# A change to a kernel

A Trainium2 kernel in raw Bass. Each change is traced through the code before it is run; then its result is given, and at the end why.

## The inputs

From the reference program:

~~~python
kernel_name = 'mk_conv_attn_hybrid_d2_conv_nchw256_r4_57004c'
~~~

The reference program's inputs, by name, type and shape:

~~~text
x: float32 [8, 64, 56, 56]
L0_conv_weight: float32 [64, 576]
L1_attn_Wq: float32 [64, 64]
L1_attn_bq: float32 [64]
L1_attn_Wk: float32 [64, 64]
L1_attn_bk: float32 [64]
L1_attn_Wv: float32 [64, 64]
L1_attn_bv: float32 [64]
L1_ffn_gate_w: float32 [64, 16]
L1_ffn_gate_b: float32 [16]
L1_ffn_w1: float32 [16, 64, 128]
L1_ffn_w2: float32 [16, 64, 128]
L1_ffn_w3: float32 [16, 128, 64]
~~~

## The kernel

This version passes the check below. Parts that the changes do not touch are left out, as marked.

~~~python
import concourse.bass as bass
from concourse import mybir
from contextlib import ExitStack
f32 = mybir.dt.float32
f32r = mybir.dt.float32r
i32 = mybir.dt.int32
u32 = mybir.dt.uint32
ALU = mybir.AluOpType
ACT = mybir.ActivationFunctionType
AX = mybir.AxisListType
BATCHES, CHANNELS, SIDE = 8, 64, 56
TOKENS = SIDE * SIDE
ROWS = 8
CHUNK = ROWS * SIDE
CHUNKS = TOKENS // CHUNK
ALL = BATCHES * CHUNKS
TILE = 112
PER = CHUNK // TILE
TILES = TOKENS // TILE
PAD = SIDE + 2
TAPS = 9
EXPERTS, HIDDEN, TOP = 16, 128, 2
SLOTS = 128
SORTED_MOST = TOP * TOKENS // SLOTS + EXPERTS - 1
SLICE = -(-SORTED_MOST // CHUNKS)
PAIRS = SLICE // 2
SORTED_TILES = SLICE * CHUNKS
DIGIT = EXPERTS.bit_length() - 1
LAST_PAIRS = -(-(SORTED_MOST - SLICE * (CHUNKS - 1)) // 2)
ALL_PAIRS = PAIRS * (CHUNKS - 1) + LAST_PAIRS
FX_PARTS = ((0, 3), (3, PAIRS))
# ... lines 32 to 58 stand in the diff
    engine.nop(nofuse=True)
class Link:
    def __init__(self, engine, sem, start):
        self.engine, self.sem, self.start, self.count = engine, sem, start, 0
    def __call__(self, instruction, apart=False):
        instruction.then_inc(self.sem, 1)
        self.count += 1
        (wait_apart if apart else type(self.engine).wait_ge)(self.engine, self.sem, ONE + self.start + self.count)
class At:
# ... lines 68 to 74 left out
    def index(self, stage):
        first = CHUNKS * self.u - LAG[stage] + (self.c if self.static else 1)
        last = first if self.static else first + CHUNKS - 3
        if last < 0:
            return 0
        if first >= ALL:
            return ALL
        return CHUNKS * self.u - LAG[stage] + self.c
    def active(self, stage):
# ... lines 84 to 87 left out
        first = CHUNKS * self.u - LAG[stage] + (self.c if self.static else 1)
        return 0 <= first < ALL
    def batch(self, stage):
        return (CHUNKS * self.u - LAG[stage] + (self.c if self.static else 1)) // CHUNKS
# ... lines 92 to 94 left out
        index = self.index("experts")
# ... lines 96 to 98 left out
    def chunk(self, stage):
        return self.index(stage) - CHUNKS * self.batch(stage)
def iterations(engine, body):
    for u in range(-2, BATCHES + 4):
        if u == -2:
            body(At(u, CHUNKS - 1))
        elif u < BATCHES + 3:
            for c in range(CHUNKS):
                body(At(u, c))
        else:
            body(At(u, 0))
# ... lines 110 to 116 stand in the diff
    out_v = out.rearrange("b c h w -> b c (h w)")
    ctx = ExitStack()
    with ctx:
        def sb(name, shape, dt=f32):
            return ctx.enter_context(nc.sbuf_tensor(name, shape, dt))
        def pb(name, shape, dt=f32):
            return ctx.enter_context(nc.psum_tensor(name, shape, dt))
        ident = sb("ident", [128, 128])
        pair_mean = sb("pair_mean", [128, 128])
        before = sb("before", [TILE, TILE])
# ... lines 127 to 132 left out
        not_first = sb("not_first", [TILE, EXPERTS * TILES])
        raw_w = sb("raw_w", [128, TAPS * CHANNELS])
        raw_a = sb("raw_a", [CHANNELS, 3, CHANNELS])
        wT = sb("wT", [128, TAPS, 128], f32r)
        wq_a = sb("wq_a", [CHANNELS, 2, CHANNELS])
        wk_a = sb("wk_a", [CHANNELS, 2, CHANNELS])
        wv_a = sb("wv_a", [CHANNELS, 2, CHANNELS])
# ... lines 140 to 147 stand in the diff
        x_st = sb("x_st", [128, CHUNK])
        gn_stats = sb("gn_stats", [128, CHUNKS, 6])
        gn_mv = sb("gn_mv", [128, 2])
        gn_mean, gn_d, gn_q, gn_e, gn_var, gn_rstd, gn_bias = [
# ... lines 152 to 160 left out
        ln2_s = sb("ln2_s", [TILE, 4, PER])
        ln_c = sb("ln_c", [TILE, PER, CHANNELS])
        ln2_c = sb("ln2_c", [TILE, PER, CHANNELS])
# ... lines 164 to 167 left out
        q_a = sb("q_a", [128, 2, CHUNK], f32r)
        q_b = sb("q_b", [128, 2, CHUNK], f32r)
        prob = [sb(f"prob{i}", [TILE, CHUNK]) for i in range(PROBS)]
        max_part = sb("max_part", [TILE, PER, CHUNKS])
        max_neg = sb("max_neg", [TILE, PER])
# ... lines 173 to 180 stand in the diff
        top8_i = sb("top8_i", [TILE, PER, 8], u32)
        top_f = sb("top_f", [TILE, PER, TOP])
        pick1 = sb("pick1", [TILE, EXPERTS, TILES])
        pick2 = sb("pick2", [TILE, EXPERTS, TILES])
# ... lines 185 to 187 left out
        picks = sb("picks", [TILE, EXPERTS, TILES])
        in_tile = sb("in_tile", [TILE, EXPERTS, TILES])
        upto = sb("upto", [TILE, EXPERTS, TILES])
        total_i = sb("total_i", [TILE, EXPERTS], i32)
        padded = sb("padded", [TILE, EXPERTS])
        run_end = sb("run_end", [TILE, EXPERTS])
        run_start = sb("run_start", [TILE, EXPERTS])
        tile_expert_f = sb("tile_expert_f", [TILE, SORTED_TILES])
        digit = sb("digit", [TILE, SLICE])
        digits = sb("digits", [TILE, CHUNKS, SLICE])
        code_f = sb("code_f", [TILE, CHUNKS, 2])
# ... lines 199 to 219 stand in the diff
        t_out = sb("t_out", [TILE, PER, 128])
        out_s = sb("out_s", [CHANNELS, CHUNK])
        ps_s = [pb(f"ps_s{i}", [128, 512]) for i in range(2)]
        ps_m = [pb(f"ps_m{i}", [128, 512]) for i in range(2)]
        ps_o = pb("ps_o", [128, 512])
        ps_x = pb("ps_x", [128, 512])
        ps_y = pb("ps_y", [128, 512])
        ps_z = pb("ps_z", [128, 512])
        started = ctx.enter_context(nc.semaphore("started"))
        names = """weights_in w12_in w_twice wt_done wt_ready w_link aug_link aug_ready qk_prod_done qk_hi_ready qk_ready consts pool_chain
            w12_link w12_ready image_in w3_in x_st_in stats_done gn_link gn_mean_ready gn_mean_done gn_dev_ready gn_var_done
            gn_var_ready gn_rstd_ready gn_scale_ready xh_in xg_ready xg_hi_ready xg_lo_ready border_ready
            conv_done xconv_ready tt_done tok_ready ln_link ln_var ln_rstd xn_link xn_ready xt_done
# ... lines 233 to 242 stand in the diff
        def cols(c):
            return bass.ds(c * CHUNK, CHUNK)
        def tiles(c):
            return bass.ds(c * PER, PER)
        def wide(ap, shape):
            return ap.to_broadcast(shape)
# ... lines 249 to 253 left out
        def _(sp):
            sp.wait_ge(started, 1)
            for half in range(2):
                for c in range(CHUNKS):
                    sp.dma_start(first_image[c][64 * half:64 * half + 64, :], x_v[0, :, c * CHUNK:(c + 1) * CHUNK])\
                        .then_inc(s["image_in"], 16)
            for half in range(2):
                sp.dma_start(raw_w[64 * half:64 * half + 64, :], conv_w).then_inc(s["weights_in"], 16)
            for m, w in enumerate((wq, wk, wv)):
                sp.dma_start(raw_a[:, m, :], w).then_inc(s["weights_in"], 16)
            for to, bias in ((wq_a[:, 0, 0:1], bq), (wk_a[:, 1, 0:1], bk), (wv_a[:, 0, 0:1], bv), (wv_a[:, 1, 0:1], bv)):
# ... lines 265 to 271 stand in the diff
                    sp.dma_start(xh[64 * half:64 * half + 64, rows, :].rearrange("p h w -> p (h w)"),
                                 x_v[b, :, bass.ds(first * SIDE, (rows.stop - rows.start) * SIDE)])\
                        .then_inc(s["xh_in"], 16)
            def load_slice(at, part):
                nxt = At(at.next_u, at.next_c) if at.static else None
                active, b, c, count = (at.active("experts"), at.batch("experts"), at.chunk("experts") + 1, PAIRS) \
                    if nxt is None else \
                    (nxt.active("experts"), nxt.batch("experts"), nxt.chunk("experts"), nxt.pair_count())
                first, last = FX_PARTS[part]
                if active and first < count:
                    if part == 0:
                        wait_apart(sp, s["scattered"], ZEROS + (b + 1) * (16 * TOP * TILES))
# ... lines 284 to 293 stand in the diff
                sp.dma_start(out_v[at.batch("combine"), :, cols(at.chunk("combine"))], out_s[:]).then_inc(s["stored"], 16)
            def body(at, following=None):
                if at.active("stats") and at.u > -2:
                    n = at.n + 2 * CHUNKS
                    wait_apart(sp, s["stats_done"], ONE + n)
                    for half in range(2):
                        sp.dma_start(x_st[64 * half:64 * half + 64, :], x_v[at.u + 2, :, cols(at.c)])\
                            .then_inc(s["x_st_in"], 16)
                if at.active("combine"):
                    k = at.index("combine")
                    wait_apart(sp, s["c_ready"], ONE + k)
                    sp.dma_start(tc[:].rearrange("p a c -> p (a c)"),
                                 kept[bass.ds(k, 1)].rearrange("a p c -> (a p) c")).then_inc(s["tc_in"], 16)
                if at.u == -2:
                    sp.wait_ge(s["stats_done"], ONE + CHUNKS)
                    sp.dma_start(w3s[:], w3.rearrange("e h c -> h e c")).then_inc(s["w3_in"], 16)
                    load_halo(0, 0, 0, slice(1, ROWS + 2), 0)
                if at.u == -1:
                    for pair in [at.c, at.c + 1] if at.static and at.c == CHUNKS - 1 else [at.c]:
                        wait_apart(sp, s["w12_ready"], ONE + pair)
                        for half in range(2):
                            for m, w in enumerate((w1, w2)):
                                sp.dma_start((th, up)[m][64 * half:64 * half + 64],
                                             w[bass.ds(pair * 2, 2)].rearrange("e c h -> c e h")).then_inc(s["w12_in"], 16)
                if at.active("post"):
                    r = at.index("post")
                    wait_apart(sp, s["o_used"], ONE + r + 1)
                    sp.dma_start(kept[bass.ds(r, 1)].rearrange("a p c -> (a p) c"),
                                 t_now[:].rearrange("p a c -> p (a c)")).then_inc(s["t_out_dma"], 16)
                if at.active("pre") and following is not None:
                    b, c, rows = following
# ... lines 325 to 331 left out
                if at.active("experts"):
                    many = 2 * at.pair_count()
                    wait_apart(sp, s["fy_ready"], ONE + at.pairs_before() + at.pair_count())
                    if at.batch("experts") >= 2:
                        wait_apart(sp, s["gathered"], ZEROS + (at.batch("experts") - 1) * (16 * TOP * TILES))
                    sp.dma_start(sorted_y[at.batch("experts") % 2][bass.ds(at.chunk("experts") * (SLICE * SLOTS), many * SLOTS)]
                                 .rearrange("(t p) c -> p t c", p=SLOTS), fy[:, 0:many, :]).then_inc(s["fy_out"], 16)
# ... lines 339 to 350 left out
            sp.wait_ge(s["stored"], ONE + 16 * ALL)
        @block.gpsimd
        def _(pool):
# ... lines 354 to 359 left out
            chain = Link(pool, s["pool_chain"], 0)
# ... lines 361 to 380 left out
            chain(g.memset(not_first[:], 1.0))
            chain(g.memset(not_first[:].rearrange("p (e t) -> p e t", t=TILES)[:, :, 0:1], 0.0))
            for part in (xg_hi, xg_lo):
                chain(g.memset(part[:].bitcast(f32), 0.0))
            for p in range(2):
                chain(g.memset(v_s[p][:, :, 0:1], 1.0))
            chain(g.memset(xn[:, :, :, 0:1].bitcast(f32), 1.0))
            chain(g.memset(wq_a[:, 1, 0:1], 0.0))
            chain(g.memset(wk_a[:, 0, 0:1], 0.0))
# ... lines 390 to 433 stand in the diff
            def norm2(at):
# ... lines 435 to 441 stand in the diff
                    wait_apart(pool, s["gn_var_ready"], ONE + at.u + 3)
                    g.tensor_tensor(gn_rstd[:], gn_var[:], minus_half[:, 0:1], ALU.pow).then_inc(s["gn_rstd_ready"], 1)
            iterations(pool, body)
        @block.scalar
        def _(act):
            a = nc.scalar
            act.wait_ge(started, 1)
            def normed(at):
                n, rows = at.index("pre"), halo(at)
                act.wait_ge(s["gn_scale_ready"], ONE + at.batch("pre") + 1)
# ... lines 452 to 455 left out
            def hold(at):
                wait_apart(act, s["o_used"], ONE + at.n)
                a.activation(tok_held[:], tok[:, tiles(at.c), :], ACT.Copy).then_inc(s["held"], 1)
            def tokens(at):
                n = at.index("pre")
                if at.attends:
                    act.wait_ge(s["held"], ONE + at.n + 1)
# ... lines 463 to 466 left out
            def turned(at):
                n = at.index("pre")
                act.wait_ge(s["xt_done"], ONE + n + 1)
                a.activation(k_a[at.batch("pre") % 2][:, cols(at.c)], ps_y[:, 0:CHUNK], ACT.Copy).then_inc(s["k_ready"], 1)
            def turned2(at):
                r = at.index("post")
                act.wait_ge(s["r_t_done"], ONE + r + 1)
                act.wait_ge(s["logit_done"], ONE + r)
                a.activation(xn2T[:], ps_y[:, 0:CHUNK], ACT.Copy).then_inc(s["r_t_ready"], 1)
            def gate_exp(at):
                r = at.index("post")
                act.wait_ge(s["gate_d_ready"], ONE + r + 1)
                act.wait_ge(s["gate_ready"], ONE + r)
                a.activation(gate_e[:], gate_d[:], ACT.Exp).then_inc(s["gate_e_ready"], 1)
            def combined(at):
                k = at.index("combine")
                act.wait_ge(s["c_t_done"], ONE + k + 1)
                act.wait_ge(s["stored"], ONE + k * 16)
                a.activation(out_s[:], ps_y[0:CHANNELS, 0:CHUNK], ACT.Copy).then_inc(s["out_ready"], 1)
            def expert(at, name, pair):
                f = at.pairs_before() + pair
# ... lines 488 to 494 stand in the diff
                    a.activation(th[:], ps_x[:].rearrange("p (t m h) -> p t m h", t=2, m=2)[:, :, 0, :],
                                 ACT.Tanh, scale=0.5).then_inc(s["th_ready"], 1)
                elif name == "turn":
                    act.wait_ge(s["ht_done"], ONE + f + 1)
                    act.wait_ge(s["y_done"], ONE + f)
                    a.activation(hidT[:], (ps_z if at.attends else ps_m[0])[:, 0:2 * SLOTS], ACT.Copy).then_inc(s["ht_ready"], 1)
                elif name == "down":
                    act.wait_ge(s["y_done"], ONE + f + 1)
                    if pair == 0:
                        act.wait_ge(s["fy_out"], ONE + at.index("experts") * 16)
                    a.activation(fy[:, 2 * pair:2 * pair + 2, :],
                                 (ps_x if at.attends else ps_m[1])[:, 0:2 * CHANNELS].rearrange("p (t c) -> p t c", c=CHANNELS),
                                 ACT.Copy, scale=0.5).then_inc(s["fy_ready"], 1)
# ... lines 508 to 517 left out
            def body(at):
                for i in range(TILES):
                    if at.attends:
                        act.wait_ge(s["s_done"], ONE + at.n * TILES + (i + 1))
                        a.activation(prob[(at.n * TILES + i) % PROBS][:], ps_s[i % 2][0:TILE, 0:CHUNK], ACT.Exp).then_inc(s["p_ready"], 1)
                    if i == Z_AFTER and at.active("post"):
                        act.wait_ge(s["pv_done"], ONE + at.index("post") * TILES + TILES)
                        act.wait_ge(s["outp_done"], ONE + at.index("post"))
                        a.activation(z_s[:], ps_o[:, 0:CHUNK], ACT.Copy).then_inc(s["z_ready"], 1)
# ... lines 527 to 537 left out
                    next_queries(0)
                    next_shift(0)
            iterations(act, body)
        @block.vector
# ... lines 542 to 548 stand in the diff
            hi = k_a[0][:, 0:512]
            minus = lambda m, many: raw_a[:, m, 0:1].to_broadcast([CHANNELS, many])
            for twin in range(2):
                v.tensor_tensor(wq_a[:, twin, KEYS], raw_a[:, 0, KEYS], minus(0, CHANNELS - 1), ALU.subtract)
                v.tensor_tensor(wk_a[:, twin, KEYS], raw_a[:, 1, KEYS], minus(1, CHANNELS - 1), ALU.subtract)
                last = v.tensor_tensor(wv_a[:, twin, KEYS], raw_a[:, 2, KEYS], minus(2, CHANNELS - 1), ALU.subtract)
            last.then_inc(s["aug_ready"], 1)
            for g in range(3):
# ... lines 557 to 561 left out
                many = min(4, TAPS - 4 * g)
                to = wT[:, 4 * g:4 * g + many, :].rearrange("p a b -> p (a b)")
                v.tensor_copy(to[0:64, :], ps_x[0:64, 0:128 * many])
                v.tensor_copy(hi[64:128, 0:128 * many], ps_x[64:128, 0:128 * many]).then_inc(s["w_link"], 1)
                dve.wait_ge(s["w_link"], ONE + g + 1)
                v.tensor_tensor(to[64:128, :], ps_x[64:128, 0:128 * many], hi[64:128, 0:128 * many].bitcast(f32),
                                ALU.subtract).then_inc(s["wt_ready"], 1)
                dve.wait_ge(s["wt_ready"], ONE + g + 1)
            dve.wait_ge(s["qk_prod_done"], ONE + 1)
            v.tensor_copy(w_out[:, 0:CHANNELS], ps_y[:, 128:128 + CHANNELS])
            v.tensor_scalar(qk_hi[:], ps_y[:, 0:128], 0.125, None, ALU.mult).then_inc(s["qk_hi_ready"], 1)
            dve.wait_ge(s["qk_hi_ready"], ONE + 1)
            v.scalar_tensor_tensor(out=qk_lo[:], in0=ps_y[:, 0:128], scalar=0.125, in1=qk_hi[:].bitcast(f32),
                                   op0=ALU.mult, op1=ALU.subtract).then_inc(s["qk_ready"], 1)
# ... lines 576 to 590 stand in the diff
                link(v.tensor_reduce(ln_s[:, 0, :], source, AX.X, ALU.add))
                link(v.tensor_scalar(ln_s[:, 1, :], ln_s[:, 0, :], 1.0 / CHANNELS, None, ALU.mult))
                link(v.tensor_tensor(ln_c[:], source, ln_s[:, 1, :].unsqueeze(2).to_broadcast([TILE, PER, CHANNELS]),
                                     ALU.subtract))
                link(v.tensor_tensor(ln_q[:], ln_c[:], ln_c[:], ALU.mult))
                link(v.tensor_reduce(ln_s[:, 1, :], ln_q[:], AX.X, ALU.add))
                v.tensor_scalar(ln_s[:, 2, :], ln_s[:, 1, :], 1.0 / CHANNELS, LN_EPS, ALU.mult, ALU.add)\
                    .then_inc(s[var_sem], 1)
            def stats(at):
                n = at.n + 2 * CHUNKS
                if at.u == -2:
                    dve.wait_ge(s["image_in"], ONE + CHUNKS * 32)
                    for c in range(CHUNKS):
                        v.bn_stats(gn_stats[:, c, :], first_image[c]).then_inc(s["stats_done"], 1)
                else:
                    dve.wait_ge(s["x_st_in"], ONE + (n - CHUNKS + 1) * 32)
                    v.bn_stats(gn_stats[:, bass.ds(at.c, 1), :].rearrange("p a b -> p (a b)"), x_st[:]).then_inc(s["stats_done"], 1)
# ... lines 608 to 621 left out
            def scale(b):
                link = Link(dve, s["gn_link"], b * 4 + 3)
                dve.wait_ge(s["gn_var_done"], ONE + b + 1)
                v.tensor_scalar(gn_var[:], ps_y[:, 1:2], GN_EPS, None, ALU.add).then_inc(s["gn_var_ready"], 1)
                dve.wait_ge(s["gn_rstd_ready"], ONE + b + 1)
                link(v.tensor_tensor(gn_q[:], gn_mean[:], gn_rstd[:], ALU.mult))
                v.tensor_scalar(gn_bias[:], gn_q[:], -1.0, None, ALU.mult).then_inc(s["gn_scale_ready"], 1)
            def normed(at):
                n, rows = at.index("pre"), halo(at)
# ... lines 631 to 633 left out
                v.tensor_copy(xg_hi[inner], xg_f[:, rows, :]).then_inc(s["xg_hi_ready"], 1)
# ... lines 635 to 649 left out
            def norm1(at):
# ... lines 651 to 653 left out
            def apply1(at):
# ... lines 655 to 670 left out
            def reduces(n, which):
                for m in which:
                    dve.wait_ge(s["max_done"], ONE + n * TILES + (m + 1))
                    v.tensor_reduce(max_part[:, m % PER, m // PER:m // PER + 1],
                                    ps_m[m % 2][0:TILE, 0:CHUNK], AX.X, ALU.max).then_inc(s["max_red"], 1)
# ... lines 676 to 679 left out
            def attended(at):
# ... lines 681 to 683 left out
                dve.wait_ge(s["held"], ONE + r + 1)
                o = ps_y[0:TILE, 0:PER * OCOLS].rearrange("p (t c) -> p t c", c=OCOLS)
                v.reciprocal(row_inv[:], o[:, :, CHANNELS]).then_inc(s["o_link"], 1)
                dve.wait_ge(s["o_link"], ONE + r + 1)
                for j in range(PER):
                    last = v.scalar_tensor_tensor(
                        out=t_now[:, j, :], in0=o[:, j, 0:CHANNELS], scalar=row_inv[:, j:j + 1],
# ... lines 691 to 700 stand in the diff
                layer_norm(Link(dve, s["ln2_link"], r * 5), t_now[:], "r_var", ln2_c, ln2_s)
# ... lines 702 to 713 stand in the diff
                link = Link(dve, s["r_link"], r * 4)
                v.tensor_tensor(logit[:], ps_y[0:TILE, 0:PER * EXPERTS].rearrange("p (t e) -> p t e", e=EXPERTS),
                                gate_bb[:].unsqueeze(1).to_broadcast([TILE, PER, EXPERTS]), ALU.add)\
                    .then_inc(s["logit_used"], 1)
                wait_apart(dve, s["logit_used"], ONE + r + 1)
# ... lines 719 to 723 left out
                v.tensor_tensor(gate_d[:], top8[:, :, 1], top8[:, :, 0], ALU.subtract).then_inc(s["gate_d_ready"], 1)
# ... lines 725 to 731 left out
            def gates_of(at):
                r, b, here = at.index("post"), at.batch("post"), tiles(at.chunk("post"))
                link = Link(dve, s["gates_link"], r * 2)
                dve.wait_ge(s["gate_e_ready"], ONE + r + 1)
# ... lines 736 to 743 left out
            def route_total(b, link):
                dve.wait_ge(s["total_done"], ONE + b + 1)
                v.tensor_copy(flat3(in_tile), ps_y[0:TILE, 0:EXPERTS * TILES]).then_inc(s["total_ready"], 1)
                dve.wait_ge(s["total_ready"], ONE + b + 1)
            def route_rank(b, link):
# ... lines 749 to 752 left out
                v.tensor_tensor(flat3(upto), flat3(upto), ps_y[0:TILE, 0:EXPERTS * TILES], ALU.add).then_inc(s["rank_ready"], 1)
# ... lines 754 to 765 left out
            def route_slots(b, link):
                v.tensor_copy(slot[:, b % 4, :, :], slot_f[:]).then_inc(s["slots_ready"], 1)
                dve.wait_ge(s["slots_ready"], ONE + b + 1)
            def route_experts(b, link, part):
# ... lines 770 to 775 left out
                if part == 4:
                    link(v.tensor_scalar(tile_expert_f[:], tile_expert_f[:], float(EXPERTS - 1), None, ALU.min))
                    link(v.tensor_tensor(digits[:], tile_expert_f[:].rearrange("p (a b) -> p a b", b=SLICE),
                                         digit[:].unsqueeze(1).to_broadcast([TILE, CHUNKS, SLICE]), ALU.mult))
                    for m, (first, last) in enumerate(FX_PARTS):
                        one = v.tensor_reduce(code_f[:, :, m], digits[:, :, 2 * first:2 * last], AX.X, ALU.add)
                    link(one)
                    v.tensor_copy(codes[:, b % 4, :, :], code_f[:]).then_inc(s["experts_ready"], 1)
            ROUTE = {15: route_total, 16: route_rank, 17: route_runs, 18: route_start, 19: lambda b, l: route_slot(b, l, 0),
                     20: lambda b, l: route_slot(b, l, 1), 21: route_slots,
                     **{22 + k: (lambda b, l, k=k: route_experts(b, l, k)) for k in range(5)}}
# ... lines 787 to 797 stand in the diff
                                           op0=ALU.add, op1=ALU.mult).then_inc(s["f_link"], 1)
                    dve.wait_ge(s["f_link"], ONE + f + 1)
                    dve.wait_ge(s["ht_done"], ONE + f)
                    v.tensor_tensor(hid[:], up[:], both[:, :, 1, :], ALU.mult).then_inc(s["hid_ready"], 1)
            def combine(at):
                k, b = at.index("combine"), at.batch("combine")
                dve.wait_ge(s["gathered"], ZEROS + (k + 1) * (16 * TOP * PER))
                dve.wait_ge(s["tc_in"], ONE + (k + 1) * 16)
                link = Link(dve, s["c_link"], k * 2)
                for m, got in enumerate((got1, got2)):
                    last = v.tensor_tensor(got[:], got[:], gates[:, b % 4, m, tiles(at.chunk("combine"))].unsqueeze(2)
                                           .to_broadcast([TILE, PER, CHANNELS]), ALU.mult)
                link(last)
                link(v.tensor_tensor(got1[:], got1[:], got2[:], ALU.add))
# ... lines 812 to 818 stand in the diff
                routes = at.static and at.c == 0 and at.active("post")
                b = at.batch("post")
                done = 0
                link = Link(dve, s["rt_link"], b * 25)
# ... lines 823 to 851 left out
        def _(pe):
# ... lines 853 to 855 left out
            twice = xg_f[:].rearrange("p h w -> p (h w)")
# ... lines 857 to 870 left out
            def maxima(n, u, which):
                for m in which:
# ... lines 873 to 881 left out
                    t.matmul(ps_m[m % 2][0:TILE, 0:CHUNK],
                             q_a[:, bass.ds(n % 2, 1), j * TILE:(j + 1) * TILE].rearrange("p a c -> p (a c)"),
                             k_a[u % 2][:, kb * CHUNK:(kb + 1) * CHUNK], start=True, stop=True).then_inc(s["max_done"], 1)
# ... lines 885 to 910 left out
            class Bank:
                def __init__(self):
                    self.readers = []
                def take(self, *readers):
                    for name, count in self.readers:
                        wait_apart(pe, s[name], ONE + count)
                    self.readers = list(readers)
            bank_x, bank_y, bank_z, bank_turn, bank_down = Bank(), Bank(), Bank(), Bank(), Bank()
# ... lines 919 to 927 left out
            def tokens(at):
# ... lines 929 to 943 left out
            def queries(n, u, c):
# ... lines 945 to 947 left out
                t.matmul(ps_y[:, 0:CHUNK], qk_lo[:], k_a[u % 2][:, cols(c)], start=False, stop=True).then_inc(s["q_done"], 1)
            def attended(at):
                r = at.index("post")
                bank_y.take(("o_used", r + 1))
                pe.wait_ge(s["z_ready"], ONE + r + 1)
                for j in range(PER):
                    last = t.matmul(ps_y[0:TILE, j * OCOLS:(j + 1) * OCOLS], z_s[:, j * TILE:(j + 1) * TILE], w_out[:],
                                    start=True, stop=True)
                last.then_inc(s["outp_done"], 1)
            def turned2(at):
                r = at.index("post")
# ... lines 959 to 965 stand in the diff
                bank_y.take(("logit_used", r + 1))
                for j in range(PER):
                    last = t.matmul(ps_y[0:TILE, j * EXPERTS:(j + 1) * EXPERTS], xn2T[:, j * TILE:(j + 1) * TILE],
                                    gate_s[:], start=True, stop=True)
                last.then_inc(s["logit_done"], 1)
            def combined(at):
                k = at.index("combine")
                bank_y.take(("out_ready", k + 1))
                wait_apart(pe, s["c_ready"], ONE + k + 1)
                for j in range(PER):
                    last = t.transpose(ps_y[:, j * TILE:(j + 1) * TILE], t_out[:, j, :], ident[0:TILE, 0:TILE])
                last.then_inc(s["c_t_done"], 1)
            def mean(at):
                if at.static and at.c == CHUNKS - 1:
# ... lines 980 to 982 left out
                    t.matmul(ps_y[:, 0:1], pair_mean[:], gn_mv[:, 0:1], start=True, stop=True).then_inc(s["gn_mean_done"], 1)
            def variance(at):
                if at.static and at.c == CHUNKS - 1:
                    b = at.u + 2
                    pe.wait_ge(s["gn_dev_ready"], ONE + b + 1)
                    t.matmul(ps_y[:, 1:2], pair_mean[:], gn_e[:], start=True, stop=True).then_inc(s["gn_var_done"], 1)
            flat_picks = picks[:].rearrange("p e t -> p (e t)")
            def route_total(b):
                bank_y.take(("total_ready", b + 1))
                pe.wait_ge(s["picks_ready"], ONE + b + 1)
                t.matmul(ps_y[0:TILE, 0:EXPERTS * TILES], ones[:], flat_picks, start=True, stop=True).then_inc(s["total_done"], 1)
            def route_rank(b):
                bank_y.take(("rank_ready", b + 1))
                t.matmul(ps_y[0:TILE, 0:EXPERTS * TILES], before[:], flat_picks, start=True, stop=True).then_inc(s["rank_done"], 1)
            picked = {}
            def expert(at, name, pair):
# ... lines 999 to 1011 stand in the diff
                    last.then_inc(s["fx_t_done"], 1)
                    for part, (first, last) in enumerate(FX_PARTS):
                        if pair == first:
                            code = pe.value_load(
                                codes[0:1, at.batch("experts") % 4, bass.ds(at.chunk("experts"), 1), part:part + 1]
                                .rearrange("p a b -> p (a b)"), min_val=0, max_val=EXPERTS ** (2 * (last - first)) - 1)
                            for j in range(2 * (last - first)):
# ... lines 1019 to 1030 stand in the diff
                    pe.wait_ge(s["hid_ready"], ONE + f + 1)
                    for j in range(2):
                        last = t.transpose((ps_z if at.attends else ps_m[0])[:, j * SLOTS:(j + 1) * SLOTS], hid[:, j, :],
                                           ident[:])
                    last.then_inc(s["ht_done"], 1)
                elif name == "down":
                    (bank_x if at.attends else bank_down).take(("fy_ready", f + 1))
                    pe.wait_ge(s["ht_ready"], ONE + f + 1)
# ... lines 1039 to 1042 left out
                    last.then_inc(s["y_done"], 1)
# ... lines 1044 to 1046 left out
            def body(at):
                pre, post, k = (at.index(n) for n in ("pre", "post", "combine"))
# ... lines 1049 to 1058 left out
                for i in range(TILES):
# ... lines 1060 to 1064 left out
                    first = i - 1 - GROUP
# ... lines 1066 to 1110 left out
~~~

## The check

Each version is built for the chip and then run in the instruction-level simulator with its race detector on. The run must end, and the outputs must be finite and agree with the reference within bounds. A version can fail by a data race, a semaphore race, a deadlock, NaN or inf, wrong values, a read of memory that it has not written, or a refusal by the build. The simulator fills memory that was never written with NaN and refuses most reads of bytes that still belong to an earlier tile. The race detector takes semaphore waits and drains, with what follows from them, as order. Queue order serves between TensorE's matmuls and transposes, except in the row-tile case below; on another engine it does not order a compute instruction's write after an earlier compute instruction's read, whatever the distance. It also counts as data races, when nothing orders them, two engines on one PSUM bank and 32-partition quadrant, reads included; two matmuls from different row tiles of one tiling mode into one bank and quadrant; and two Pool instructions in which different Q7 cores both read or both write the same 16 partitions, the cores being counted from each operand's start partition. A wait on an engine's compute instruction covers its earlier compute instructions. Most reads of SBUF or PSUM bytes last written under another tensor's name are refused, padding included.

## Change 1, to the kernel above

~~~diff
--- before.py
+++ after.py
@@ -32,27 +32,27 @@
 OCOLS = CHANNELS + 1
 GN_EPS, LN_EPS = 1e-5, 1e-5
 ONE = 1
-ZEROS = 16 * CHUNKS
+ZEROS = 2 * 16 * CHUNKS
 assert SLICE % 2 == 0 and TOKENS % CHUNK == 0 and 0 < LAST_PAIRS <= FX_PARTS[0][1]
 LAG = {"pre": -CHUNKS, "post": 1, "scatter": 1 + CHUNKS, "experts": 1 + 2 * CHUNKS, "combine": 1 + 3 * CHUNKS}
-STEPS = [(2, "pre", "normed"), (3, "scatter", "rows"),
+STEPS = [(2, "pre", "normed"),
          (4, "post", "attended"), (4, "post", "residual"), (4, "post", "norm2"), (4, "pre", "conv"), (4, "pre", "convolved"),
-         (6, "held", "hold"), (6, "post", "apply2"), (7, "pre", "tokens"), (8, "post", "turned2"), (8, "pre", "norm1"),
+         (6, "held", "hold"), (7, "pre", "tokens"), (7, "post", "apply2"), (8, "post", "turned2"), (8, "pre", "norm1"),
          (10, "post", "gate"), (11, "post", "picked"), (12, "post", "gate_exp"), (12, "pre", "apply1"),
          (13, "post", "gates"), (14, "pre", "turned"), (19, "combine", "combine"), (21, "combine", "combined"), (21, "stats", "stats"),
          (22, "stats", "mean"), (23, "stats", "deviation"), (24, "stats", "variance"), (25, "stats", "scale")]
 EXPERT_STEPS = sorted(
     (at + 5 * g, order, name, g) for g in range(PAIRS) for at, order, name in
-    ((1, 1, "fx"), (1, 2, "fx_low"), (3, 3, "hidden"), (3, 4, "gated"), (5, 0, "turn"), (7, 2, "down")))
+    ((1, 1, "fx"), (3, 3, "hidden"), (3, 4, "gated"), (5, 0, "turn"), (7, 2, "down")))
 EXPERT_STEPS_ALONE = sorted(
     (at + 4 * g, order, name, g) for g in range(PAIRS) for at, order, name in
-    ((0, 0, "fx"), (0, 1, "fx_low"), (3, 0, "hidden"), (3, 1, "gated"), (5, 0, "turn"), (8, 1, "down")))
+    ((0, 0, "fx"), (3, 0, "hidden"), (3, 1, "gated"), (5, 0, "turn"), (8, 1, "down")))
 NEXT_QUERIES = 0
 KEYS = slice(1, CHANNELS)
 MAX_FROM, MAX_TO = 2, 25
 GROUP = 4
 Z_AFTER = 2
-PROBS = 8
+PROBS = 6
 SHIFT = 26
 def wait_apart(engine, sem, value):
     engine.wait_ge(sem, value)
@@ -110,7 +110,7 @@
 def build(nc, x, conv_w, wq, bq, wk, bk, wv, bv, gate_w, gate_b, w1, w2, w3, out):
     def scratch(name, shape):
         return nc.dram_tensor(name, shape, f32, kind="Internal").ap()
-    sorted_x = [scratch(f"sorted_x{p}", (2 * ALL_PAIRS * SLOTS, CHANNELS)) for p in range(2)]
+    sorted_x = [scratch(f"sorted_x{p}", (2 * ALL_PAIRS * SLOTS, 2 * CHANNELS)) for p in range(2)]
     sorted_y = [scratch(f"sorted_y{p}", (2 * ALL_PAIRS * SLOTS, CHANNELS)) for p in range(2)]
     kept = scratch("kept", (ALL, TILE, PER * CHANNELS))
     x_v = x.rearrange("b c h w -> b c (h w)")
@@ -140,8 +140,7 @@
         qk_hi = sb("qk_hi", [128, 128], f32r)
         qk_lo = sb("qk_lo", [128, 128], f32r)
         w_out = sb("w_out", [128, OCOLS])
-        w_hi = sb("w_hi", [128, 2 * HIDDEN], f32r)
-        w12 = sb("w12", [128, EXPERTS, 2 * HIDDEN], f32r)
+        w12 = [sb(f"w12_{part}", [128, EXPERTS, 2 * HIDDEN], f32r) for part in ("hi", "lo")]
         w3s = sb("w3s", [HIDDEN, EXPERTS, CHANNELS])
         gate_s = sb("gate_s", [128, EXPERTS])
         gate_bb = sb("gate_bb", [TILE, EXPERTS])
@@ -173,8 +172,7 @@
         z_s = sb("z_s", [128, CHUNK])
         row_inv = sb("row_inv", [TILE, PER])
         t_now = sb("t_now", [TILE, PER, CHANNELS])
-        xn2 = sb("xn2", [TILE, TILES, CHANNELS])
-        xn2_now = sb("xn2_now", [TILE, PER, 128])
+        xn2 = sb("xn2", [TILE, TILES, 2, CHANNELS], f32r)
         xn2T = sb("xn2T", [128, CHUNK])
         logit = sb("logit", [TILE, PER, EXPERTS])
         top8 = sb("top8", [TILE, PER, 8])
@@ -199,21 +197,16 @@
         codes = sb("codes", [TILE, 4, CHUNKS, 2], i32)
         slot_f = sb("slot_f", [TILE, TOP, TILES])
         slot = sb("slot", [TILE, 4, TOP, TILES], u32)
-        row_now = sb("row_now", [TILE, PER, CHANNELS])
-        slot_to = sb("slot_to", [TILE, TOP, PER], u32)
-        slot_of = sb("slot_of", [TILE, TOP, PER], u32)
         fx = sb("fx", [SLOTS, SLICE, 2, CHANNELS])
-        fx_hi = sb("fx_hi", [128, 2 * SLOTS], f32r)
-        fx_lo = sb("fx_lo", [128, 2 * SLOTS], f32r)
+        fxT = sb("fxT", [128, 2 * SLOTS], f32r)
         th = sb("th", [SLOTS, 2, HIDDEN])
         up = sb("up", [SLOTS, 2, HIDDEN])
         hid = sb("hid", [SLOTS, 2, HIDDEN])
         hidT = sb("hidT", [HIDDEN, 2 * SLOTS])
         fy = sb("fy", [SLOTS, SLICE, CHANNELS])
-        first_st = sb("first_st", [128, 2 * CHUNK])
-        spare = (first_st[:], w3s[:].rearrange("p e c -> p (e c)"),
+        spare = (w3s[:].rearrange("p e c -> p (e c)"),
                  fx[:].rearrange("p t a c -> p (t a c)"))
-        first_image = [at[:, half * CHUNK:(half + 1) * CHUNK] for at in spare for half in range(2)] + [x_st[:]]
+        first_image = [at[:, half * CHUNK:(half + 1) * CHUNK] for at in spare for half in range(2)] + [z_s[:], xn2T[:], x_st[:]]
         got1 = sb("got1", [TILE, PER, CHANNELS])
         got2 = sb("got2", [TILE, PER, CHANNELS])
         tc = sb("tc", [TILE, PER, CHANNELS])
@@ -233,10 +226,10 @@
             q_done q_ready k_ready
             qa_ready max_done max_red maxneg_ready shiftT_done shift_ready s_done p_ready pv_done
             z_ready outp_done o_link o_used t_out_dma
-            ln2_link r_var r_rstd r_xn_ready r_t_done r_t_ready logit_done r_link gates_link logit_used gate_d_ready gate_e_ready
+            ln2_link r_var r_rstd xn2_link r_xn_ready r_t_done r_t_ready logit_done r_link gates_link logit_used gate_d_ready gate_e_ready
             gate_ready picks_ready total_done total_ready rank_done rank_ready rt_link slots_ready experts_ready
-            slot_to_ready row_ready held scattered fx_a_in fx_b_in fx_t_done fx_hi_ready fx_lo_ready h_done th_ready f_link hid_ready ht_done
-            ht_ready y_done fy_ready fy_out slot_of_ready gathered tc_in c_link c_ready c_t_done out_ready
+            held scattered fx_a_in fx_b_in fx_t_done fxT_ready h_done th_ready f_link hid_ready ht_done
+            ht_ready y_done fy_ready fy_out gathered tc_in c_link c_ready c_t_done out_ready
             stored""".split()
         s = {n: ctx.enter_context(nc.semaphore(n)) for n in names}
         block = ctx.enter_context(nc.Block())
@@ -265,7 +258,8 @@
                 sp.dma_start(to, bias.rearrange("(c a) -> c a", a=1)).then_inc(s["weights_in"], 16)
             sp.dma_start(gate_bb[:], gate_b.rearrange("(a c) -> a c", a=1).partition_broadcast(TILE)
                          .rearrange("p a c -> p (a c)")).then_inc(s["weights_in"], 16)
-            sp.dma_start(gate_s[0:CHANNELS, :], gate_w).then_inc(s["weights_in"], 16)
+            for half in range(2):
+                sp.dma_start(gate_s[64 * half:64 * half + 64, :], gate_w).then_inc(s["weights_in"], 16)
             def load_halo(b, c, first, rows, count):
                 wait_apart(sp, s["xconv_ready"], ONE + count)
                 for half in range(2):
@@ -284,10 +278,9 @@
                     if at.active("experts"):
                         wait_apart(sp, s["fx_t_done"], ONE + at.pairs_before() + min(last, at.pair_count()))
                     last = min(last, count)
-                    for twice in range(2):
-                        sp.dma_start(fx[:, 2 * first:2 * last, twice, :],
-                                     sorted_x[b % 2][bass.ds((c * SLICE + 2 * first) * SLOTS, 2 * (last - first) * SLOTS)]
-                                     .rearrange("(t p) c -> p t c", p=SLOTS)).then_inc((s["fx_a_in"], s["fx_b_in"])[part], 16)
+                    sp.dma_start(fx[:, 2 * first:2 * last, :, :].rearrange("p t a c -> p t (a c)"),
+                                 sorted_x[b % 2][bass.ds((c * SLICE + 2 * first) * SLOTS, 2 * (last - first) * SLOTS)]
+                                 .rearrange("(t p) c -> p t c", p=SLOTS)).then_inc((s["fx_a_in"], s["fx_b_in"])[part], 16)
             def store_out(at):
                 k = at.index("combine")
                 wait_apart(sp, s["out_ready"], ONE + k + 1)
@@ -390,44 +383,42 @@
             chain(g.memset(w_out[:], 0.0))
             for half in range(2):
                 chain(g.memset(w_out[64 * half:64 * half + 1, CHANNELS:OCOLS], 1.0))
-            chain(g.memset(gate_s[CHANNELS:128, :], 0.0))
-            chain(g.memset(xn2_now[:, :, CHANNELS:128], 0.0))
             chain(g.memset(t_out[:, :, CHANNELS:128], 0.0))
             chain(g.memset(fy[:], 0.0))
             g.memset(gn_q[:], 0.0).then_inc(s["consts"], 1)
             for p in range(2):
                 for c in range(CHUNKS):
                     many = min(SLICE, 2 * ALL_PAIRS - c * SLICE)
-                    g.dma_start(sorted_x[p][c * SLICE * SLOTS:(c * SLICE + many) * SLOTS]
-                                .rearrange("(t p) c -> p t c", p=SLOTS), fy[:, 0:many, :]).then_inc((s["scattered"], s["gathered"])[p], 16)
+                    for half in range(2):
+                        g.dma_start(sorted_x[p][c * SLICE * SLOTS:(c * SLICE + many) * SLOTS, half * CHANNELS:(half + 1) * CHANNELS]
+                                    .rearrange("(t p) c -> p t c", p=SLOTS), fy[:, 0:many, :])\
+                            .then_inc((s["scattered"], s["gathered"])[p], 16)
             pool.wait_ge(s["scattered"], ZEROS + 0)
             pool.wait_ge(s["gathered"], ZEROS + 0)
             def scatter(at):
                 m, b = at.index("scatter"), at.batch("scatter")
                 wait_apart(pool, s["slots_ready"], ONE + b + 1)
                 wait_apart(pool, s["scattered"], ZEROS + m * (16 * TOP * PER))
+                wait_apart(pool, s["r_xn_ready"], ONE + m + 1)
                 if b >= 2:
-                    wait_apart(pool, s["fx_a_in"], ONE + (b - 1) * CHUNKS * 32)
-                    wait_apart(pool, s["fx_b_in"], ONE + (b - 1) * (CHUNKS - 1) * 32)
-                g.tensor_copy(slot_to[:], slot[:, b % 4, :, tiles(at.chunk("scatter"))]).then_inc(s["slot_to_ready"], 1)
-                wait_apart(pool, s["slot_to_ready"], ONE + m + 1)
-                wait_apart(pool, s["row_ready"], ONE + m + 1)
-                for j in range(PER):
+                    wait_apart(pool, s["fx_a_in"], ONE + (b - 1) * CHUNKS * 16)
+                    wait_apart(pool, s["fx_b_in"], ONE + (b - 1) * (CHUNKS - 1) * 16)
+                for j in range(at.chunk("scatter") * PER, (at.chunk("scatter") + 1) * PER):
                     for k in range(TOP):
                         g.indirect_dma_start(
-                            out=sorted_x[b % 2], out_offset=bass.IndirectOffsetOnAxis(ap=slot_to[:, k, j:j + 1], axis=0),
-                            in_=row_now[:, j, :], in_offset=None).then_inc(s["scattered"], 16)
+                            out=sorted_x[b % 2], out_offset=bass.IndirectOffsetOnAxis(ap=slot[:, b % 4, k, j:j + 1], axis=0),
+                            in_=xn2[:, j, :, :].bitcast(f32).rearrange("p a c -> p (a c)"), in_offset=None).then_inc(s["scattered"], 16)
             def gather(at):
                 k, b = at.index("combine"), at.batch("combine")
                 wait_apart(pool, s["fy_out"], ONE + (b + 1) * CHUNKS * 16)
                 wait_apart(pool, s["c_ready"], ONE + k)
-                g.tensor_copy(slot_of[:], slot[:, b % 4, :, tiles(at.chunk("combine"))]).then_inc(s["slot_of_ready"], 1)
-                wait_apart(pool, s["slot_of_ready"], ONE + k + 1)
+                wait_apart(pool, s["slots_ready"], ONE + b + 1)
                 for j in range(PER):
+                    tile = at.chunk("combine") * PER + j
                     for m, got in enumerate((got1, got2)):
                         g.indirect_dma_start(
                             out=got[:, j, :], out_offset=None, in_=sorted_y[b % 2],
-                            in_offset=bass.IndirectOffsetOnAxis(ap=slot_of[:, m, j:j + 1], axis=0)).then_inc(s["gathered"], 16)
+                            in_offset=bass.IndirectOffsetOnAxis(ap=slot[:, b % 4, m, tile:tile + 1], axis=0)).then_inc(s["gathered"], 16)
             def norm1(at):
                 wait_apart(pool, s["ln_var"], ONE + at.index("pre") + 1)
                 g.tensor_tensor(ln_s[:, 3, :], ln_s[:, 2, :], minus_half[0:TILE, :], ALU.pow).then_inc(s["ln_rstd"], 1)
@@ -435,7 +426,7 @@
                 wait_apart(pool, s["r_var"], ONE + at.index("post") + 1)
                 g.tensor_tensor(ln2_s[:, 3, :], ln2_s[:, 2, :], minus_half[0:TILE, :], ALU.pow).then_inc(s["r_rstd"], 1)
             def body(at):
-                for stage, name in (("post", norm2), ("pre", norm1), ("combine", gather), ("scatter", scatter)):
+                for stage, name in (("scatter", scatter), ("post", norm2), ("pre", norm1), ("combine", gather)):
                     if at.active(stage):
                         name(at)
                 if at.active("stats") and at.static and at.c == CHUNKS - 1:
@@ -488,7 +479,7 @@
                 if name == "fx":
                     act.wait_ge(s["fx_t_done"], ONE + f + 1)
                     act.wait_ge(s["h_done"], ONE + f)
-                    a.activation(fx_hi[:], ps_z[:, 0:2 * SLOTS], ACT.Copy).then_inc(s["fx_hi_ready"], 1)
+                    a.activation(fxT[:], ps_z[:, 0:2 * SLOTS], ACT.Copy).then_inc(s["fxT_ready"], 1)
                 elif name == "hidden":
                     act.wait_ge(s["h_done"], ONE + f + 1)
                     act.wait_ge(s["hid_ready"], ONE + f)
@@ -542,7 +533,7 @@
         def _(dve):
             v = nc.vector
             dve.wait_ge(started, 1)
-            dve.wait_ge(s["weights_in"], ONE + 16 * 11)
+            dve.wait_ge(s["weights_in"], ONE + 16 * 12)
             dve.wait_ge(s["consts"], ONE + 1)
             taps = raw_w[:, 0:TAPS * CHANNELS].rearrange("p (c k) -> p k c", k=TAPS)
             twice = xg_f[:].rearrange("p h w -> p (h w)")[:, 0:512]
@@ -576,15 +567,10 @@
             def expert_weights(pair):
                 dve.wait_ge(s["w12_in"], ONE + (pair + 1) * 4 * 16)
                 for m, raw in enumerate((th, up)):
-                    to = w12[:, bass.ds(pair * 2, 2), m * HIDDEN:(m + 1) * HIDDEN]
-                    hi = w_hi[:].rearrange("p (e h) -> p e h", h=HIDDEN)
-                    v.tensor_copy(to[0:64], raw[0:64])
-                    v.tensor_copy(hi[64:128], raw[64:128]).then_inc(s["w12_link"], 1)
-                    dve.wait_ge(s["w12_link"], ONE + pair * 3 + 2 * m + 1)
-                    last = v.tensor_tensor(to[64:128], raw[64:128], hi[64:128].bitcast(f32), ALU.subtract)
-                    if m == 0:
-                        last.then_inc(s["w12_link"], 1)
-                        dve.wait_ge(s["w12_link"], ONE + pair * 3 + 2)
+                    hi, lo = [part[:, bass.ds(pair * 2, 2), m * HIDDEN:(m + 1) * HIDDEN] for part in w12]
+                    v.tensor_copy(hi, raw[:]).then_inc(s["w12_link"], 1)
+                    dve.wait_ge(s["w12_link"], ONE + pair * 2 + m + 1)
+                    last = v.tensor_tensor(lo, raw[:], hi.bitcast(f32), ALU.subtract)
                 last.then_inc(s["w12_ready"], 1)
                 dve.wait_ge(s["w12_ready"], ONE + pair + 1)
             def layer_norm(link, source, var_sem, ln_c, ln_s):
@@ -691,10 +677,6 @@
                         in1=tok_held[:, j, :],
                         op0=ALU.mult, op1=ALU.add)
                 last.then_inc(s["o_used"], 1)
-            def rows(at):
-                m = at.index("scatter")
-                dve.wait_ge(s["scattered"], ZEROS + m * (16 * TOP * PER))
-                v.tensor_copy(row_now[:], xn2[:, tiles(at.chunk("scatter")), :]).then_inc(s["row_ready"], 1)
             def norm2(at):
                 r = at.index("post")
                 dve.wait_ge(s["o_used"], ONE + r + 1)
@@ -702,12 +684,14 @@
             def apply2(at):
                 r = at.index("post")
                 if at.active("scatter"):
-                    dve.wait_ge(s["row_ready"], ONE + at.index("scatter") + 1)
+                    dve.wait_ge(s["scattered"], ZEROS + (at.index("scatter") + 1) * (16 * TOP * PER))
                 dve.wait_ge(s["r_rstd"], ONE + r + 1)
-                for to in (xn2[:, tiles(at.chunk("post")), :], xn2_now[:, :, 0:CHANNELS]):
-                    last = v.tensor_tensor(to, ln2_c[:], ln2_s[:, 3, :].unsqueeze(2).to_broadcast([TILE, PER, CHANNELS]),
-                                           ALU.mult)
-                last.then_inc(s["r_xn_ready"], 1)
+                link = Link(dve, s["xn2_link"], r * 2)
+                hi, lo = [xn2[:, tiles(at.chunk("post")), part, :] for part in range(2)]
+                link(v.tensor_tensor(ln2_c[:], ln2_c[:], ln2_s[:, 3, :].unsqueeze(2).to_broadcast([TILE, PER, CHANNELS]),
+                                     ALU.mult))
+                link(v.tensor_copy(hi, ln2_c[:]))
+                v.tensor_tensor(lo, ln2_c[:], hi.bitcast(f32), ALU.subtract).then_inc(s["r_xn_ready"], 1)
             def gate(at):
                 r, b, here = at.index("post"), at.batch("post"), tiles(at.chunk("post"))
                 dve.wait_ge(s["logit_done"], ONE + r + 1)
@@ -787,11 +771,7 @@
             route_links = {}
             def expert(at, name, pair):
                 f = at.pairs_before() + pair
-                if name == "fx_low":
-                    dve.wait_ge(s["fx_hi_ready"], ONE + f + 1)
-                    v.tensor_tensor(fx_lo[:], ps_z[:, 0:2 * SLOTS], fx_hi[:].bitcast(f32), ALU.subtract)\
-                        .then_inc(s["fx_lo_ready"], 1)
-                elif name == "gated":
+                if name == "gated":
                     dve.wait_ge(s["th_ready"], ONE + f + 1)
                     both = ps_x[:].rearrange("p (t m h) -> p t m h", t=2, m=2)
                     v.scalar_tensor_tensor(out=up[:], in0=th[:], scalar=1.0, in1=both[:, :, 0, :],
@@ -812,7 +792,7 @@
                 dve.wait_ge(s["c_t_done"], ONE + k)
                 v.tensor_tensor(t_out[:, :, 0:CHANNELS], tc[:], got1[:], ALU.add).then_inc(s["c_ready"], 1)
             events = {"normed": normed, "convolved": conv, "norm1": norm1,
-                      "apply1": apply1, "residual": attended, "rows": rows, "norm2": norm2, "apply2": apply2, "picked": gate,
+                      "apply1": apply1, "residual": attended, "norm2": norm2, "apply2": apply2, "picked": gate,
                       "gates": gates_of, "combine": combine,
                       "stats": stats, "deviation": last_of_image(deviation), "scale": last_of_image(scale)}
             def body(at):
@@ -959,7 +939,7 @@
                 bank_y.take(("r_t_ready", r + 1))
                 wait_apart(pe, s["r_xn_ready"], ONE + r + 1)
                 for j in range(PER):
-                    last = t.transpose(ps_y[:, j * TILE:(j + 1) * TILE], xn2_now[:, j, :], ident[0:TILE, 0:TILE])
+                    last = t.transpose(ps_y[:, j * TILE:(j + 1) * TILE], xn2[:, at.chunk("post") * PER + j, :, :].bitcast(f32).rearrange("p a c -> p (a c)"), ident[0:TILE, 0:TILE])
                 last.then_inc(s["r_t_done"], 1)
             def gate(at):
                 r = at.index("post")
@@ -999,13 +979,13 @@
                 f = at.pairs_before() + pair
                 if name == "fx":
                     if pair == FX_PARTS[0][0]:
-                        pe.wait_ge(s["fx_a_in"], ONE + (at.index("experts") + 1) * 32)
+                        pe.wait_ge(s["fx_a_in"], ONE + (at.index("experts") + 1) * 16)
                     if pair == FX_PARTS[1][0]:
-                        pe.wait_ge(s["fx_b_in"], ONE + (at.batch("experts") * (CHUNKS - 1) + at.chunk("experts") + 1) * 32)
+                        pe.wait_ge(s["fx_b_in"], ONE + (at.batch("experts") * (CHUNKS - 1) + at.chunk("experts") + 1) * 16)
                     if pair == 0:
                         pe.wait_ge(s["w3_in"], ONE + 16)
                         pe.wait_ge(s["experts_ready"], ONE + at.batch("experts") + 1)
-                    bank_z.take(("fx_lo_ready", f + 1))
+                    bank_z.take(("fxT_ready", f + 1))
                     for j in range(2):
                         last = t.transpose(ps_z[:, j * SLOTS:(j + 1) * SLOTS],
                                            fx[:, 2 * pair + j, :, :].rearrange("p a b -> p (a b)"), ident[:])
@@ -1019,12 +999,12 @@
                                 picked[2 * first + j] = (code >> (j * DIGIT)) & (EXPERTS - 1)
                 elif name == "hidden":
                     bank_x.take(("hid_ready", f + 1))
-                    pe.wait_ge(s["fx_lo_ready"], ONE + f + 1)
+                    pe.wait_ge(s["fxT_ready"], ONE + f + 1)
                     for j in range(2):
-                        for part in (fx_hi, fx_lo):
-                            last = t.matmul(ps_x[:, j * 2 * HIDDEN:(j + 1) * 2 * HIDDEN], part[:, j * SLOTS:(j + 1) * SLOTS],
-                                            w12[:, bass.ds(picked[2 * pair + j], 1), :].rearrange("p a b -> p (a b)"),
-                                            start=(part is fx_hi), stop=(part is fx_lo))
+                        for part in range(2):
+                            last = t.matmul(ps_x[:, j * 2 * HIDDEN:(j + 1) * 2 * HIDDEN], fxT[:, j * SLOTS:(j + 1) * SLOTS],
+                                            w12[part][:, bass.ds(picked[2 * pair + j], 1), :].rearrange("p a b -> p (a b)"),
+                                            start=(part == 0), stop=(part == 1))
                     last.then_inc(s["h_done"], 1)
                 elif name == "turn":
                     (bank_z if at.attends else bank_turn).take(("ht_ready", f + 1))
~~~

### Trace

**Step 1, the hunks in order.**
- Constants: `ZEROS` goes 112 to 224, `rows` and `fx_low` leave the steps, `apply2` moves to 7, `PROBS` 8 to 6.
- `sorted_x` rows widen to 128 floats.
- `w_hi`/`w12` become `w12_hi`/`w12_lo`.
- `xn2` gains a hi/lo axis as f32r; `xn2_now`, `row_now`, `slot_to`, `slot_of`, `fx_lo` and `first_st` leave; `fx_hi` becomes `fxT`.
- `first_image` uses `z_s` and `xn2T`.
- Semaphore names change: `xn2_link` and `fxT_ready` are new.
- `gate_s` is loaded in two halves.
- One DMA per fx slice part; waits on it are rescaled to 16.
- Pool: zero fills double, scatter and gather read `slot` directly, scatter goes first.
- Act writes `fxT`; DVE: `expert_weights`, `apply2`; PE: `turned2`, `fx`, `hidden`.

**Step 2, zero fill.** CHUNKS=7, SLICE=10, ALL_PAIRS=32. For p=0, c=0..6 gives many=10 six times, then 4. Two halves of 7 DMAs at 16 give 224 = `ZEROS`, on `scattered` for p=0 and `gathered` for p=1. Destination columns 0:64 and 64:128 match `fy` at [128, many, 64]. Pool waits for both full values before any scatter, so no partial count is used.

**Step 3, weights_in.** raw_w 2, raw_a 3, biases 4, gate_bb 1, gate_s 2: total 12, and DVE waits `16 * 12`. The upper half of `gate_s`, once memset, is now written by the second DMA. PE reads it only after DVE work that follows this wait.

**Step 4, first image.** `spare` gives four pieces of 448 columns (w3s has 1024, fx 1280), then `z_s`, `xn2T`, `x_st`: seven. Could act write `z_s` or `xn2T` too early? The first such writes come in "post", after act waited `gn_scale_ready`, which DVE raises after all seven `bn_stats`. The w3 load waits `ONE + CHUNKS`. No early overwrite is possible there.

**Step 5, expert weights.** Per pair: copy hi, increment `w12_link`, wait pair*2+m+1, subtract into lo. Values for pair 0 are 1 and 2, for pair 7 15 and 16 (plus ONE). `hi` is no longer a shared scratch, so the dropped third link guarded only the removed reuse. The final lo raises `w12_ready`. Both halves of th/up hold the same weights, and all 128 partitions are written.

**Step 6, arithmetic.** A sorted row is [hi|lo], and its transpose puts hi on partitions 0-63 and lo on 64-127. Part 0 gives (hi+lo)·W_hi, part 1 adds (hi+lo)·W_lo. `start` is true for part 0 only, and the j=0 group closes before j=1 opens, so the bit clearing of a second start harms nothing (the Trainium skill, PSUM page). The gate sees hi·g+lo·g with `gate_s` doubled. Values agree with the reference closely.

**Step 7, apply2.** `link` values r*2+1 and r*2+2 match two increments per call. The multiply in place is linked before the copy, and the copy before the subtract. Is the next `ln2_c` write ordered after the subtract's read? The subtract raises `r_xn_ready`; PE transposes, act raises `r_t_ready`, PE raises `logit_done`, and DVE waits for it in `gate` before the next `norm2`. Ordered.

**Step 8, reuse of xn2.** At iteration n, post is n-1 and scatter is n-8: the same chunk. DVE waits `(at.index("scatter") + 1) * (16 * TOP * PER)`, that is all eight DMAs of this very iteration. The older PE transpose is covered by `logit_done`. At r=0..6 scatter is inactive and no reader exists; at r=7, m=0 is active. No write overtakes a DMA read.

**Step 9, can that new wait deadlock?** Pool runs scatter first. It needs `slots_ready` b+1: routing for batch u-1 runs at (u,0), and its first scatter is at (u,1). It needs `r_xn_ready` m+1, seven iterations old. It needs fx_a_in at (b-1)*7*16: with batch b chunk 0 at (b+1,1), experts already finished batch b-2 at (b+1,0). Pool's preceding gather waits on `fy_out` of a batch whose last slice ran an iteration earlier, and `c_ready` k. The preceding pow at c=6 waits on DVE's earlier `deviation`/`scale` work of that same iteration. Nothing waits on DVE beyond `apply2` of iteration n. The wait graph is acyclic here.

**Step 10, slice loads.** One DMA moves [128, t, 128] on both sides. Counts: 7 per batch for a, 6 for b (the last slice has 2 pairs, so part 3:5 is skipped). PE's index+1 times 16 fits. Each load after the first waits on `fx_t_done` after PE consumed the last, so two loads of one semaphore are not in flight together. `scattered` per batch is 8*7*16 = 896 = 16*TOP*TILES, unchanged.

**Step 11, direct slot offsets.** `slot[:, b % 4, k, j:j + 1]` is [112,1] with integer j, because `iterations` passes Python ints. Overwrite by batch b+4 happens at (b+5,0); the last gather of b is at (b+4,0), and DVE waited on `gathered` there. The row source is [112,128] f32, matching the sorted_x row.

**Step 12, ps_z and fxT.** Act is now the sole reader after the fx transpose; `bank_z.take(("fxT_ready", f + 1))` guards the next PE write. Act waits `h_done` ONE+f before overwriting `fxT`. `up` is rewritten only after `th_ready`, which follows PE's `bank_x` take of `hid_ready`.

**Step 13, PROBS=6.** Act waits only `s_done` before writing a prob. The PV lines are left out; `first = i - 1 - GROUP` suggests tiles 0..3 are consumed at i=5 and 4..7 at i=9. Under that reading tile 6 needs PV 0 (step 5), tile 9 needs PV 3 (step 5), and tile 10 needs PV 4, issued at step 9 before S(10). Across the edge, 28 is a multiple of 4, so tile 30 needs PV 24 at step 1 of the next body, in line with `Z_AFTER = 2`. Six slots are exactly enough; the deciding lines are unseen.

**Step 14, space.** Added: 16384 + 7168 = 23552 B. Removed: w_hi 1024, xn2_now 2048, row_now 1024, slots 64, fx_lo 1024, first_st 3584, two probs 3584 = 12352. Net +11200 B per partition. The total cannot be formed because many allocations are left out.

**Step 15, weighing.** No printed line gives a fault. The riskiest new access is the DMA read of `xn2` against `apply2`'s write, closed by `dve.wait_ge(s["scattered"], ZEROS + (at.index("scatter") + 1) * (16 * TOP * PER))`. What remains is the SBUF total and the tight prob ring. The forecast is a pass.

Verdict before the run: it passes the check (chance of passing: 80 in 100).

### Result

The version passed the check.

## Why change 1 passed

A near version failed with a semaphore race:

~~~text
SemaphoreRace: DVE (I-22619) waits for semaphore $183 scattered >= 5728, which can be met by Pool (I-4413) (incremented it to 5616), Pool (I-4416) (incremented it to 5632), Pool (I-4419) (incremented it to 5648), Pool (I-4422) (incremented it to 5664), Pool (I-4425) (incremented it to 5680), Pool (I-4428) (incremented it to 5696), Pool (I-4431) (incremented it to 5712), Pool (I-4434) (incremented it to 5728) and also by Pool (I-4425) (incremented it to 5680), Pool (I-4428) (incremented it to 5696), Pool (I-4431) (incremented it to 5712), Pool (I-4434) (incremented it to 5728), Pool (I-4478) (incremented it to 5744), Pool (I-4481) (incremented it to 5760), Pool (I-4484) (incremented it to 577 [cut]
~~~

From that version to this one:

~~~diff
--- before.py
+++ after.py
@@ -399,4 +399,5 @@
                 m, b = at.index("scatter"), at.batch("scatter")
                 wait_apart(pool, s["slots_ready"], ONE + b + 1)
+                wait_apart(pool, s["scattered"], ZEROS + m * (16 * TOP * PER))
                 wait_apart(pool, s["r_xn_ready"], ONE + m + 1)
                 if b >= 2:
~~~

The easiest place to break is the new DVE wait in `apply2`: `dve.wait_ge(s["scattered"], ZEROS + (at.index("scatter") + 1) * (16 * TOP * PER))`. It stands before the writes of `xn2` and must mean that the eight row DMAs of scatter m have landed. Every scatter raises the same semaphore by 8 * 16 = 128.

What gives the count that meaning is Pool's `wait_apart(pool, s["scattered"], ZEROS + m * (16 * TOP * PER))`. Scatter m+1 issues nothing until all of scatter m has arrived.

The near version lacks only that line. Its message names the DVE wait for 5728 = 224 + 43 * 128, so m = 42. The eight increments to 5616 through 5728 are that scatter's, yet 5744 and 5760, likely the next scatter's, can also fill the count. `r_xn_ready` m+1 was raised seven iterations earlier and does not hold Pool back.

The rule is the message's: different sets of increments must not meet one wait. The DMA page of the Trainium skill states the same hazard for two DMAs in flight on one semaphore. On a chip, DVE could overwrite an `xn2` row that a DMA still reads; not run.

The trace in hindsight. The forecast was right. Step 8 and step 15 rest on the DVE wait for all eight DMAs, which is the right access. Neither asks whether later DMAs could fill that count, so the Pool wait that makes it sound is never named; step 9 looks at Pool's waits only for deadlock. Recounted: 224 for `ZEROS`, 896 per batch, 23552 less 12352 = 11200 B. Step 13 rested on left-out PV lines and step 14 had no total; the result settles both for this build and simulator run.

To carry over. When a change makes an engine wait on a shared DMA semaphore before reusing a buffer, check that the next group of DMAs on that semaphore cannot be issued until the previous group has fully landed.
